# Overlapping the end of the first diffusion step with the start of the second: last-tile ordering, query and parts prefetch, bisection split, coarse search placement

A Trainium2 kernel in raw Bass, reviewed for correctness before it was run.

## The reference

~~~python
import numpy as np
import jax
import jax.numpy as jnp
def _softmax(x, axis=-1):
    return jax.nn.softmax(x, axis=axis)
def _gelu(x):
    return jax.nn.gelu(x, approximate=True)
def _silu(x):
    return jax.nn.silu(x)
def _sigmoid(x):
    return jax.nn.sigmoid(x)
def _layernorm(x, axis=-1, eps=1e-05):
    m = jnp.mean(x, axis=axis, keepdims=True)
    v = jnp.var(x, axis=axis, keepdims=True)
    return (x - m) / jnp.sqrt(v + eps)
def _scatter_add(tgt, idx, src, axis=0):
    return tgt.at[idx].add(src)
def _segment_sum(src, seg, n):
    return jax.ops.segment_sum(src, seg, n)
kernel_name = 'mk_adj_preln_d2_adj_r2_d8d229'
def setup_inputs(seed: int=0):
    np.random.seed(seed)
    _w = jnp.asarray
    def _rec_inputs():
        import jax
        import jax.numpy as jnp
        _gk = jax.random.key(seed)
        x = -0.0002928 + 1 * jax.random.normal(jax.random.fold_in(_gk, 1), (3327, 256), jnp.float32)
        _a = jax.random.bernoulli(jax.random.fold_in(_gk, 2), 0.00120228, (3327, 3327))
        _a = jnp.logical_or(_a, jnp.eye(3327, dtype=bool))
        _af = _a.astype(jnp.float32)
        adj = _af
        return (x, adj)
    x, adj = _rec_inputs()
    def _L0_gnn_setup():
        import jax, jax.numpy as jnp
        import numpy as np
        N = 4096
        F_IN = 256
        F_OUT = 256
        DENSITY = 0.01
        key = jax.random.key(seed)
        k_x, k_adj, k_w, k_b = jax.random.split(key, 4)
        input_features = jax.random.normal(k_x, (N, F_IN), dtype=jnp.float32)
        adj = (jax.random.uniform(k_adj, (N, N)) < DENSITY).astype(jnp.float32)
        idx = jnp.arange(N)
        adj = adj.at[idx, idx].set(1.0)
        W = jax.random.normal(k_w, (F_IN, F_OUT), dtype=jnp.float32) / np.sqrt(F_IN)
        b = jax.random.normal(k_b, (F_OUT,), dtype=jnp.float32) * 0.01
        return {'input_features': input_features, 'adj': adj, 'W': W, 'b': b}
    _L0_gnn_all = _L0_gnn_setup()
    _L0_gnn_in = {k: v for k, v in _L0_gnn_all.items() if k in ('W', 'b')}
    del _L0_gnn_all
    def _L1_gnn_setup():
        import jax, jax.numpy as jnp
        import numpy as np
        N, D_IN, D_ATTN, STEPS, P_NUC, TAU = (2048, 256, 64, 2, 0.9, 1.0)
        LN_EPS = 1e-05
        def _xavier(key, shape):
            fan_in, fan_out = (shape[-2], shape[-1])
            lim = np.sqrt(6.0 / (fan_in + fan_out))
            return jax.random.uniform(key, shape, jnp.float32, -lim, lim)
        def _adj_from_feats(Xa, W1, W2, W3):
            Q = Xa @ W1
            K = Xa @ W3
            logits = Q @ W2 @ K.T / TAU
            idx = jnp.argsort(-logits, axis=1)
            vals = jnp.take_along_axis(logits, idx, axis=1)
            csum = jnp.cumsum(jax.nn.softmax(vals, axis=1), axis=1)
            k_i = jnp.sum(csum < P_NUC, axis=1) + 1
            ranks = jnp.arange(logits.shape[1])[None, :]
            keep_sorted = ranks < k_i[:, None]
            inv = jnp.argsort(idx, axis=1)
            keep = jnp.take_along_axis(keep_sorted, inv, axis=1)
            masked = jnp.where(keep, logits, -jnp.inf)
            return jax.nn.softmax(masked, axis=1)
        key = jax.random.key(seed)
        ks = jax.random.split(key, 9)
        return {'X': jax.random.normal(ks[0], (N, D_IN), jnp.float32), 'S': jax.random.uniform(ks[1], (N, N), jnp.float32), 'W1': _xavier(ks[2], (D_IN, D_ATTN)), 'W2': _xavier(ks[3], (D_ATTN, D_ATTN)), 'W3': _xavier(ks[4], (D_IN, D_ATTN)), 'U1': _xavier(ks[5], (STEPS, D_IN, D_IN)), 'U2': _xavier(ks[6], (STEPS, D_IN, D_IN)), 'U3': _xavier(ks[7], (STEPS, D_IN, D_IN)), 'gamma': jnp.ones((D_IN,), jnp.float32), 'beta': jnp.zeros((D_IN,), jnp.float32)}
    _L1_gnn_all = _L1_gnn_setup()
    _L1_gnn_in = {k: v for k, v in _L1_gnn_all.items() if k in ('W1', 'W2', 'W3', 'U1', 'U2', 'U3', 'gamma', 'beta')}
    del _L1_gnn_all
    return {'x': x, 'adj': adj, 'L0_gnn_W': _L0_gnn_in['W'], 'L0_gnn_b': _L0_gnn_in['b'], 'L1_gnn_W1': _L1_gnn_in['W1'], 'L1_gnn_W2': _L1_gnn_in['W2'], 'L1_gnn_W3': _L1_gnn_in['W3'], 'L1_gnn_U1': _L1_gnn_in['U1'], 'L1_gnn_U2': _L1_gnn_in['U2'], 'L1_gnn_U3': _L1_gnn_in['U3'], 'L1_gnn_gamma': _L1_gnn_in['gamma'], 'L1_gnn_beta': _L1_gnn_in['beta']}
def reference(x, adj, L0_gnn_W, L0_gnn_b, L1_gnn_W1, L1_gnn_W2, L1_gnn_W3, L1_gnn_U1, L1_gnn_U2, L1_gnn_U3, L1_gnn_gamma, L1_gnn_beta):
    import jax
    import jax.numpy as jnp
    def _L0_gnn_ref(input_features, adj, W, b):
        import jax, jax.numpy as jnp
        import numpy as np
        N = 4096
        F_IN = 256
        F_OUT = 256
        DENSITY = 0.01
        A = (adj != 0).astype(input_features.dtype)
        hidden = input_features @ W + b
        deg = jnp.sum(A, axis=0)
        return A @ hidden / deg[:, None]
    def _L1_gnn_ref(X, S, W1, W2, W3, U1, U2, U3, gamma, beta):
        import jax, jax.numpy as jnp
        import numpy as np
        N, D_IN, D_ATTN, STEPS, P_NUC, TAU = (2048, 256, 64, 2, 0.9, 1.0)
        LN_EPS = 1e-05
        def _xavier(key, shape):
            fan_in, fan_out = (shape[-2], shape[-1])
            lim = np.sqrt(6.0 / (fan_in + fan_out))
            return jax.random.uniform(key, shape, jnp.float32, -lim, lim)
        def _adj_from_feats(Xa, W1, W2, W3):
            Q = Xa @ W1
            K = Xa @ W3
            logits = Q @ W2 @ K.T / TAU
            idx = jnp.argsort(-logits, axis=1)
            vals = jnp.take_along_axis(logits, idx, axis=1)
            csum = jnp.cumsum(jax.nn.softmax(vals, axis=1), axis=1)
            k_i = jnp.sum(csum < P_NUC, axis=1) + 1
            ranks = jnp.arange(logits.shape[1])[None, :]
            keep_sorted = ranks < k_i[:, None]
            inv = jnp.argsort(idx, axis=1)
            keep = jnp.take_along_axis(keep_sorted, inv, axis=1)
            masked = jnp.where(keep, logits, -jnp.inf)
            return jax.nn.softmax(masked, axis=1)
        n = X.shape[0]
        S = S + jnp.eye(n, dtype=X.dtype)
        Rf = S / jnp.clip(S.sum(axis=1, keepdims=True), 1e-12)
        Rb = S / jnp.clip(S.sum(axis=0), 1e-12)[:, None]
        Xf, Xb, Xa = (X, X, X)
        Z = jnp.zeros_like(X)
        for s in range(STEPS):
            A = _adj_from_feats(Xa, W1, W2, W3)
            Xf = Rf @ Xf
            Xb = Rb @ Xb
            Xa = A @ Xa
            Z = Z + (Xf @ U1[s] + Xb @ U2[s] + Xa @ U3[s])
        Y = X + Z
        mu = Y.mean(axis=-1, keepdims=True)
        var = Y.var(axis=-1, keepdims=True)
        return (Y - mu) / jnp.sqrt(var + LN_EPS) * gamma + beta
    h = jnp.maximum(_layernorm(x, axis=-1), 0.0)
    x = x + _L0_gnn_ref(h, adj, L0_gnn_W, L0_gnn_b)
    h = jnp.maximum(_layernorm(x, axis=-1), 0.0)
    x = x + _L1_gnn_ref(h, adj, L1_gnn_W1, L1_gnn_W2, L1_gnn_W3, L1_gnn_U1, L1_gnn_U2, L1_gnn_U3, L1_gnn_gamma, L1_gnn_beta)
    return x
_drawn_inputs = setup_inputs
def setup_inputs(seed=0):
    import zlib
    import numpy as np
    out = dict(_drawn_inputs(seed))
    spreads = {'L1_gnn_gamma': (1.0, 0.2), 'L1_gnn_beta': (0.0, 0.1)}
    factors = {'L0_gnn_b': 4.508}
    for name, (base, spread) in spreads.items():
        noise = np.random.default_rng([zlib.crc32(name.encode()), seed]).standard_normal(out[name].shape)
        drawn = base * np.exp(spread * noise) if base else spread * noise
        out[name] = jnp.asarray(drawn.astype(out[name].dtype))
    for name, factor in factors.items():
        out[name] = (out[name] * factor).astype(out[name].dtype)
    return out
~~~

## The kernel before

This version passed the check below.

Parts that the change does not touch are left out, as marked.

~~~python
import math
import numpy as np
import concourse.bass as bass
from concourse import mybir
class Idx:
    def __init__(self, g, off, base=0, unroll=2):
        self.g, self.off, self.base, self.unroll = g, off, base, unroll
        self.static = isinstance(g, int)
        self.t = unroll * g + off
        self.n = unroll * g + (off + base)
        self.slot = off % 2
        self.third = off % 3
        self.use = unroll // 2 * g + (off + base) // 2
        self.use_here = unroll // 2 * g + off // 2
    def __add__(self, d):
        return Idx(self.g, self.off + d, self.base, self.unroll)
    def inside(self, tiles):
        return not self.static or 0 <= self.t < tiles
    def ring(self, per, c):
        s = per * (self.off + self.base) + c
        return s % 2, per * (self.unroll // 2) * self.g + s // 2
def gnn_program(nc, x, adj, W, b, W1, W2, W3, U1, U2, U3, gamma, beta, out):
    f32, f16, i32 = mybir.dt.float32, mybir.dt.float16, mybir.dt.int32
    ALU, ACT, AX = mybir.AluOpType, mybir.ActivationFunctionType, mybir.AxisListType
    P = 128
    N, D = x.shape
    DA = W2.shape[0]
    KD = D // P
    T = -(-N // P)
    NP = T * P
    LAST = N - (T - 1) * P
    EPS = 1e-5
    SCALE = 1024.0
    NUCLEUS = 0.9
    CW = 512
    HT = T // 2
    HW = HT * P
    LCH = [(c, min(CW, HW - c)) for c in range(0, HW, CW)]
    TCH = [(c, min(7, T - c)) for c in range(0, T, 7)]
    HCH = [(c, min(8, T - c)) for c in range(0, T, 8)]
    NT, NH = len(TCH), len(HCH)
    TAKES = [(q, 0, 2, w) for q, (c, w) in enumerate(LCH[:-1])] + [(len(LCH) - 1, 0, 1, LCH[-1][1]), (len(LCH) - 1, 1, 1, N - HW - LCH[-1][0])]
    NL, NM = len(TAKES), 2 * len(LCH)
    RANGE = math.log(N / (1 - NUCLEUS)) + 0.01
    ROUGH = (0, 3)
    BISECTIONS = (4, 3)
    ACT_BISECTIONS = (3, 3)
    EARLY_BISECTIONS = (0, 3)
    AIM = (6.0, 16.0)
    CUT_AIM = (6.0, 24.0)
    VERIFIED = (0, 1)
    SEGMENTS = (8, 16)
    SORTED = (24, 40)
    WSUB = (N + 1) // 4
    MARGIN = 0.45
    MOVES = []
    for rough, fine in zip(ROUGH, BISECTIONS):
        half = RANGE / 2 ** (rough + 1) + (MARGIN if rough else 0.0)
        MOVES.append([RANGE / 2 ** (e + 2) for e in range(rough)] + [half / 2 ** (e + 1) for e in range(fine)])
    GMAX, RMAX = max(SEGMENTS), max(SORTED)
    KMAX = 2 + max(b + v for b, v in zip(BISECTIONS, VERIFIED)) + 1
    MOST = max(ACT_BISECTIONS)
    FIRST_BISECTIONS = (0, 0)
    LEVELS = [[r + f if r == 0 else 0] + [r + a] * (T - 1) for r, f, a in zip(ROUGH, FIRST_BISECTIONS, ACT_BISECTIONS)]
    def levels_before(q, t):
        return sum(LEVELS[v][w] for v in range(q + 1) for w in range(t % 3, T if v < q else t, 3))
    fill = {}
    FEW_ROUNDS = 4
    MORE_ROUNDS = 24
    ALL_ROUNDS = -(-N // 8)
    LOOKS = 3
    BIG = 2.0 ** 40
    TAKE = 6
    assert T == 2 * HT and NT == len(LCH) == 4
    links = {}
    adjT_d = nc.dram_tensor("adjT_d", [T, P, T * P], f16, kind="Internal").ap()
    q_d = nc.dram_tensor("q_d", [2, T, DA, P], f32, kind="Internal").ap()
    x1_d = nc.dram_tensor("x1_d", [P, T * D], f32, kind="Internal").ap()
    y_d = nc.dram_tensor("y_d", [T, P, D], f32, kind="Internal").ap()
    fb_d = nc.dram_tensor("fb_d", [T, P, 4 * D], f16, kind="Internal").ap()
    xa_d = nc.dram_tensor("xa_d", [T, P, D], f32, kind="Internal").ap()
    def sb(name, shape, dt):
        return nc.alloc_sbuf_tensor(name, shape, dt)
    sem_names = {}
    def sem(name):
        if name not in sem_names:
            sem_names[name] = nc.alloc_semaphore(name)
# ... lines 88 to 117 left out
    GROUPS = [(t, min(4, e - t)) for b, e in ((0, HT), (HT, T)) for t in range(b, e, 4)]
# ... lines 119 to 191 left out
    pairs = [nc.alloc_psum_tensor(f"banks{2 * i}", [P, 2 * CW], f32) for i in range(4)]
    bank = [pairs[i // 2][:, i % 2 * CW:(i % 2 + 1) * CW] for i in range(8)]
    pt_ps = [pairs[1], pairs[0]]
    def key_tiles(s, t, n):
        h = t // HT
        c = (s * HT + t - h * HT) * P
# ... lines 198 to 200 left out
    class Chain:
        def __init__(self, eng, name, base=0):
            self.eng, self.sem, self.base, self.count = eng, sem(name), base, 0
        def link(self, ins, hold=False):
            self.count += 1
            ins.then_inc(self.sem, 1)
            self.eng.wait_ge(self.sem, self.base + self.count)
            if hold:
                nc.vector.memset(tick[:, 0:1], 0.0)
# ... lines 210 to 212 left out
        def wait(self):
            self.eng.wait_ge(self.sem, self.base + self.count)
        def all_done(self):
            self.eng.wait_ge(self.sem, self.base + self.count)
            nc.vector.memset(tick[:, 0:1], 0.0)
    def inverse_deviation(dve, call, name, base, scale, t0, t1):
# ... lines 219 to 235 left out
    AHEAD = 6
# ... lines 237 to 273 left out
    OUT_GROUPS = [(t, 6) for t in range(0, T - 2, 6)]
# ... lines 275 to 281 left out
    DVE_SPLIT = [t for t in range(T) if t % 5 in (1, 3)]
    ACT_SPLIT = [t for t in range(T) if t not in DVE_SPLIT]
    def bc(v):
        return v.partition_broadcast(P)
    XH = T // 2
    with nc.Block() as block:
        @block.sync
        def _(sp):
# ... lines 290 to 298 left out
            sp.dma_start(w1_sb[:, :, :], W1.rearrange("(k p) n -> p k n", p=P)).then_inc(sem("w_loaded"), 16)
            sp.dma_start(wqk_sb[:, :, DA:2 * DA], W3.rearrange("(k p) n -> p k n", p=P)).then_inc(sem("w_loaded"), 16)
            sp.dma_start(w2_sb, W2).then_inc(sem("w_loaded"), 16)
            def body(i):
# ... lines 303 to 339 left out
        def _(act):
            act.wait_ge(sem("w1t_psum"), 1)
            nc.scalar.activation(w1t_sb[:, :, :].rearrange("p k c -> p (k c)"), bank[4][0:DA, 0:KD * P], ACT.Copy).then_inc(sem("w1t"), 1)
            act.wait_ge(sem("wq_psum"), 1)
            nc.scalar.activation(wqk_sb[:, :, 0:DA], bank[5][:, 0:KD * DA].rearrange("p (k c) -> p k c", c=DA), ACT.Copy).then_inc(sem("wq"), 1)
            act.wait_ge(sem("adj_pad"), 2)
            def body(i):
# ... lines 347 to 370 left out
            for q, t in enumerate(ACT_SPLIT):
# ... lines 372 to 375 left out
                act.wait_ge(sem("split_normed"), q + 1)
                nc.scalar.activation(parts[:, t, 0:D], xo_sb[q % 2][:, :], ACT.Copy).then_inc(sem("split_hi"), 1)
            adj_sweep(act, body)
        @block.vector
        def _(dve):
# ... lines 381 to 427 left out
            for q in range(0, len(DVE_SPLIT), 2):
# ... lines 429 to 435 left out
                for u, t in two:
                    nc.vector.scalar_tensor_tensor(out=parts[:, t, D:2 * D], in0=xf_sb[u][:, :], scalar=0.0, in1=parts[:, t, 0:D],
                                                   op0=ALU.max, op1=ALU.subtract).then_inc(sem("split_lo_v"), 1)
                dve.wait_ge(sem("split_lo_v"), q + len(two))
            adj_sweep(dve, body)
        @block.tensor
        def _(pe):
# ... lines 443 to 453 left out
            def body(i):
# ... lines 455 to 471 left out
                if i.inside(T):
                    if i.static and i.t == 0:
                        pe.wait_ge(sem("split_lo"), len(ACT_SPLIT))
                        pe.wait_ge(sem("split_lo_v"), len(DVE_SPLIT))
                    pe.wait_ge(sem2("at_ready")[i.slot], NH * (i.use + 1))
                    pe.wait_ge(sem2("agg_sum")[i.slot], i.use)
# ... lines 478 to 490 left out
    with nc.Block() as block:
        @block.sync
        def _(sp):
# ... lines 494 to 497 left out
            for g, (t0, n) in enumerate(GROUPS):
# ... lines 499 to 501 left out
                if g == 2:
                    sp.wait_ge(sem2("q_stored")[0], 16)
                    for m in range(2):
                        for h in range(2):
                            sp.dma_start(qs[m][h * DA:(h + 1) * DA, :], q_d[0, m]).then_inc(sem2("step_q_loaded")[m], 16)
            for u in range(2):
                sp.wait_ge(sem2("q_stored")[u], 16 * ((len(GROUPS) + 1 - u) // 2))
            sp.wait_ge(sem("x1_stored"), 16)
            sp.wait_ge(sem("u_loaded"), 48)
        @block.vector
        def _(dve):
# ... lines 513 to 523 left out
            for g, (t0, n) in enumerate(GROUPS):
                for t in range(t0, t0 + n):
                    dve.wait_ge(sem("hi_done"), t + 1)
                    nc.vector.scalar_tensor_tensor(out=parts[:, t, D:2 * D], in0=xa[:, t, :], scalar=SCALE,
                                                   in1=parts[:, t, 0:D], op0=ALU.mult, op1=ALU.subtract).then_inc(sem("lo_done"), 1)
                dve.wait_ge(sem("qk_psum"), g + 1)
                if g >= 2:
                    dve.wait_ge(sem2("q_stored")[g % 2], 16 * (g // 2))
                nc.vector.tensor_copy(q4[g % 2][:, 0:n * P], bank[4 + g % 2][0:DA, 0:n * P]).then_inc(sem("q_out"), 1)
                nc.vector.tensor_copy(key_tiles(0, t0, n), bank[4 + g % 2][DA:2 * DA, 0:n * P]).then_inc(sem("k_out"), 1)
        @block.gpsimd
        def _(pool):
# ... lines 536 to 541 left out
        def _(act):
            layernorm_sqrt(act, 1, 0, HT)
            act.wait_ge(sem("ln_ready"), 2)
            def turned(g):
                n = GROUPS[g][1] * P
                act.wait_ge(sem("XT_psum"), g + 1)
                if g >= 2:
                    act.wait_ge(sem("qk_psum"), g - 1)
                for c in range(KD):
                    nc.scalar.activation(xT[g % 2][:, c, 0:n], bank[2 * (g % 2) + c][:, 0:n], ACT.Copy).then_inc(sem("XT"), 1)
            for g, (t0, n) in enumerate(GROUPS):
                if t0 + n == HT:
# ... lines 554 to 564 left out
        def _(pe):
            def turn(g):
                t0, n = GROUPS[g]
                pe.wait_ge(sem("xa_done"), t0 + n)
                if g >= 2:
                    pe.wait_ge(sem("XT"), KD * (g - 1))
                for c in range(KD):
                    for t in range(n):
# ... lines 573 to 575 left out
            for g, (t0, n) in enumerate(GROUPS):
                if g + 1 < len(GROUPS):
                    turn(g + 1)
                pe.wait_ge(sem("XT"), KD * (g + 1))
                if g >= 2:
                    pe.wait_ge(sem("q_out"), g - 1)
                    pe.wait_ge(sem("k_out"), g - 1)
                for c in range(KD):
                    last = nc.tensor.matmul(bank[4 + g % 2][:, 0:n * P], wqk_sb[:, c, :], xT[g % 2][:, c, 0:n * P],
                                            start=(c == 0), stop=(c == KD - 1))
                last.then_inc(sem("qk_psum"), 1)
    def diffusion_step(s):
        first = s == 0
        AB, EARLY, SUB = ACT_BISECTIONS[s], EARLY_BISECTIONS[s], ROUGH[s]
        G, R = SEGMENTS[s], SORTED[s]
# ... lines 591 to 604 left out
        with nc.Block() as block:
            @block.sync
            def _(sp):
                def body(i):
                    j, k = i + 1, i + -1
                    if j.inside(T):
                        after(sp, "sx_psum", j + -1)
                        sp.dma_start(at[j.slot][:, :, :].rearrange("p t c -> p (t c)"), adjT_d[dyn(j)])\
                            .then_inc(S2("at_loaded")[j.slot], 16)
                    for ahead in ((2, 3) if i.static and i.t == -2 else (3,)):
                        m = i + ahead
                        if first and T <= m.t < T + 2:
                            after(sp, "negmax", m + -1)
                            sp.wait_ge(S("qo_stored"), 16 * 2)
                            for h in range(2):
                                sp.dma_start(qs[m.slot][h * DA:(h + 1) * DA, :], q_d[1, m.t - T]).then_inc(S2("q_loaded")[m.slot], 16)
                        if m.inside(T) and m.t >= 2:
                            after(sp, "negmax", m + -1)
                            for h in range(2):
                                sp.dma_start(qs[m.slot][h * DA:(h + 1) * DA, :], q_d[s, dyn(m)]).then_inc(S2("q_loaded")[m.slot], 16)
                    if not first and i.static and i.t == -2:
                        for n, u in enumerate((U1, U2, U3)):
                            sp.dma_start(u_sb[:, n, :, :], u[s].rearrange("(k p) n -> p k n", p=P)).then_inc(S("u_loaded"), 16)
                        for h in range(2):
                            hs = slice(h * T // 2, (h + 1) * T // 2)
                            sp.dma_start(parts_fb[:, hs, :], fb_d[hs].rearrange("t p c -> p t c")).then_inc(S("fb_loaded"), 16)
                        sp.dma_start(xa[:, :, :], xa_d.rearrange("t p d -> p t d")).then_inc(S("xa_loaded"), 16)
                    if not first and i.inside(T):
                        sp.wait_ge(S2("y_stored")[i.slot], 16 * i.use)
                        sp.dma_start(y_sb[i.slot][:, :], y_d[dyn(i)]).then_inc(S2("y_loaded")[i.slot], 16)
                    if first and k.inside(T):
                        sp.wait_ge(S2("xo")[k.slot], k.use + 1)
                        sp.dma_start(xa_d[dyn(k)], xo_sb[k.slot][:, :]).then_inc(S2("xo_stored")[k.slot], 16)
                        sp.wait_ge(S2("fb_lo")[k.slot], 2 * (k.use + 1))
                        sp.dma_start(fb_d[dyn(k)], fb_sb[:, :]).then_inc(S2("fb_stored")[k.slot], 16)
                        sp.wait_ge(S("qk_done"), k.n + 1)
                        sp.dma_start(q_d[1, dyn(k)], qo[:, :]).then_inc(S("qo_stored"), 16)
                    if k.inside(T) and (first or not k.static or k.t < T - 2):
                        sp.wait_ge(S2("y_done")[k.slot], k.use + 1)
                        sp.dma_start(y_d[dyn(k)], y_sb[k.slot][:, :]).then_inc(S2("y_stored")[k.slot], 16)
                    if not first and i.static and i.t == T - 1:
                        sp.wait_ge(S("logits_psum"), NM * 2 * T)
                        sp.dma_start(gamma_bc, bc(gamma)).then_inc(sem("scale_in"), 16)
                        sp.dma_start(beta_bc, bc(beta)).then_inc(sem("scale_in"), 16)
                        sp.wait_ge(S("sx_psum"), 2 * T)
                        sp.dma_start(x1_in.rearrange("p t d -> p (t d)"), x1_d).then_inc(sem("x1_in"), 16)
                        for u in range(2):
# ... lines 652 to 655 left out
                if first:
                    sp.wait_ge(S("qo_stored"), 16 * T)
                    for u in range(2):
                        sp.wait_ge(S2("xo_stored")[u], 16 * (T // 2))
                        sp.wait_ge(S2("fb_stored")[u], 16 * (T // 2))
                    for u in range(2):
                        sp.wait_ge(S2("y_stored")[u], 16 * (T // 2))
                else:
# ... lines 664 to 670 left out
                    for r0, r1 in ((0, even), (even, LAST)):
                        if r1 > r0:
                            sp.dma_start(out[(T - 1) * P + r0:(T - 1) * P + r1, :], yall[r0:r1, T - 1, :]).then_inc(sem("out_stored"), 16)
                    sp.wait_ge(sem("out_stored"), 16 * (len(OUT_GROUPS) + (3 if LAST % 16 and LAST > 16 else 2)))
            @block.gpsimd
            def _(pool):
# ... lines 677 to 719 left out
                def body(i):
# ... lines 721 to 734 left out
                    if first and k.inside(T):
                        pool.wait_ge(S2("xfb")[k.slot], 2 * (k.use + 1))
                        pool.wait_ge(S2("fb_stored")[1 - k.slot], 16 * (k + 1).use)
                        ch.add(nc.gpsimd.tensor_copy(fb_sb[:, 0:D], xf_sb[k.slot][:, :]))
                        ch.link(nc.gpsimd.tensor_scalar(xk_sb[:, :], xb_sb[k.slot][:, :], kappa[:, :], None, ALU.mult))
# ... lines 740 to 754 left out
            def _(act):
                act.wait_ge(S("search_consts"), 1)
                STEPS = ((), (0, 1), (), (2, 3), (), (4, 5)) if first else ((), (4, 5), (6, 7), (8, 9), (), (11,))
# ... lines 758 to 764 left out
                def sums(j, n):
# ... lines 766 to 776 left out
                    if not second:
                        if signs:
                            act.wait_ge(signs["sem"], signs["count"])
                        nc.scalar.activation(junk_a[:, 0:w], pb[u][:, 0:w], ACT.Relu, scale=sign, bias=t, accum_out=over[u][:, 0:1])\
                            .then_inc(S("relu_sum"), 1)
                    else:
                        relus.count += 1
                        relus.wait()
                        nc.scalar.activation(junk_a[:, 0:w], pb[u][:, 0:w], ACT.Sign, scale=sign, bias=t, accum_out=over[u][:, 1:2])\
                            .then_inc(S3("sums")[u], 1)
                        signs.update({"sem": S3("sums")[u], "count": before + e + 1})
                def body(i):
                    j, k, m = i + 1, i + -1, i + 2
                    def own_turned(k):
                        act.wait_ge(S("xoT_psum"), k.n + 1)
                        nc.scalar.activation(zt[:, 4:6, :].rearrange("p k c -> p (k c)"), bank[4][:, D:2 * D], ACT.Copy).then_inc(S("xoT"), 1)
                    def queries_keys(q):
                        act.wait_ge(S("z_psum"), q.n + 1)
                        act.wait_ge(S("qo_stored"), 16 * q.n)
                        nc.scalar.activation(qo[:, :], bank[7][0:DA, D:D + P], ACT.Copy)
                        nc.scalar.activation(key_tiles(1, q.t, 1), bank[7][DA:2 * DA, D:D + P], ACT.Copy)\
                            .then_inc(S("qk_done"), 1)
                    for c, (t0, n) in enumerate(TCH):
                        if k.inside(T):
                            sl, use = k.ring(NT, c)
                            act.wait_ge(S2("pt_psum")[sl], use + 1)
                            act.wait_ge(S2("pt_used")[sl], use)
                            nc.scalar.activation(pt[sl][:, 0:n * P], pt_ps[sl][:, 0:n * P], ACT.Copy).then_inc(S2("pt")[sl], 1)
                        if first and c == NT - 1 and (k + -1).inside(T):
                            queries_keys(k + -1)
                        if not first and c == 1 and (k + -1).inside(T):
                            y = k + -1
                            act.wait_ge(S("z_psum"), y.n + 1)
                            if not y.static or y.t > 0:
                                act.wait_ge(S("y_sum"), y.t)
                            nc.scalar.activation(z_sb, bank[7][:, 0:D], ACT.Copy).then_inc(S("z_copy"), 1)
                        if j.inside(T):
                            for n in STEPS[c]:
# ... lines 815 to 827 left out
                            if m.t > 0:
                                exponentials(m)
                            for n in range(0, 2):
                                sums(m, n)
                        if j.inside(T):
                            sums(j, 10)
                    if k.inside(T):
                        act.wait_ge(S("fbT_psum"), k.n + 1)
                        act.wait_ge(S("z_psum"), k.n)
                        nc.scalar.activation(zt[:, 0:4, :].rearrange("p k c -> p (k c)"), bank[7][:, :], ACT.Copy,
                                             scale=(1.0 / SCALE if first else 1.0)).then_inc(S("fbT"), 1)
                        if not first:
                            own_turned(k)
                    if j.inside(T):
                        for n in STEPS[NT + 1]:
                            sums(j, n)
                    if first and k.inside(T):
                        own_turned(k)
                    if first and i.t == T + 1:
                        exponentials(nxt)
                    if m.inside(T):
                        if first:
                            exponentials(m)
                        else:
                            for n in range(2, 4):
                                sums(m, n)
                    if i.inside(T):
                        act.wait_ge(S("sx_psum"), i.n + 1)
                        if first:
                            for n, sc in enumerate((rinv, cinv)):
# ... lines 858 to 869 left out
            def _(dve):
                K = 2 + BISECTIONS[s]
# ... lines 872 to 885 left out
                def search(i):
# ... lines 887 to 892 left out
                        dve.sem_inc(S("p_ready"), 1)
                    dve.wait_ge(S("p_ready"), i.n + 1)
                    main = ch
                    AB = ACT_BISECTIONS[s]
                    if i.static and i.t == 0:
                        AB = FIRST_BISECTIONS[s]
                    for e in range(AB, BISECTIONS[s]):
                        if e < ACT_BISECTIONS[s]:
                            ch = Chain(dve, "step_fill", base=sum(fill.values()))
                        else:
                            ch = main
                        ch.link(nc.vector.scalar_tensor_tensor(out=below[:, 0:N], in0=p, scalar=th[:, 2 + e:3 + e], in1=p,
                                                               op0=ALU.is_ge, op1=ALU.mult, accum_out=ms[:, 2 + e:3 + e]))
                        if e < BISECTIONS[s] - 1:
                            d = MOVES[s][SUB + e]
                            up, down = math.exp(d), math.exp(-d)
                            ch.link(nc.vector.tensor_scalar(factor[:, :], ms[:, 2 + e:3 + e], tg, up - down, ALU.is_ge, ALU.mult))
                            ch.link(nc.vector.scalar_tensor_tensor(out=th[:, 3 + e:4 + e], in0=factor[:, :], scalar=down,
                                                                   in1=th[:, 2 + e:3 + e], op0=ALU.add, op1=ALU.mult))
                        if e < ACT_BISECTIONS[s]:
                            fill[s, e] = ch.count
                    ch = main
                    def bracket(K):
                        t, m = th[:, 0:K], ms[:, 0:K]
                        nc.vector.tensor_scalar(least[:, 0, 0:K], m, tg, BIG, ALU.is_ge, ALU.mult)
                        nc.vector.tensor_scalar(least[:, 1, 0:K], m, tg, BIG, ALU.is_lt, ALU.mult)
                        nc.vector.scalar_tensor_tensor(out=most[:, 0, 0:K], in0=m, scalar=tg, in1=t, op0=ALU.is_ge, op1=ALU.mult)
# ... lines 920 to 1043 left out
                def add_z(k):
                    if not k.inside(T):
                        return
                    if first:
                        dve.wait_ge(S("z_psum"), k.n + 1)
                        dve.wait_ge(S("qk_done"), k.n + 1)
                        dve.wait_ge(S2("y_stored")[k.slot], 16 * k.use)
                        nc.vector.tensor_tensor(y_sb[k.slot][:, :], bank[7][:, 0:D], xa[:, k.t, :], ALU.add).then_inc(S2("y_done")[k.slot], 1)
                    else:
                        dve.wait_ge(S("y_sum"), k.t + 1)
                        nc.vector.bn_stats(stats[:, k.t, :], y_sb[k.slot][:, :]).then_inc(S2("y_done")[k.slot], 1)
                def take_logits(j, c0, c1):
                    if not j.inside(T):
                        return
# ... lines 1058 to 1067 left out
                    if c1 < NL:
                        return
                    dve.wait_ge(S("logits_free"), NL * (j.n + 1))
                    nc.vector.tensor_reduce(negmax[j.third][:, :], mine, AX.X, ALU.max, negate=True).then_inc(S("negmax"), 1)
                def a_round(ch, tg):
# ... lines 1073 to 1116 left out
                def finish(t0, t1):
# ... lines 1118 to 1123 left out
                    for h, (u0, n) in enumerate(OUT_GROUPS if t0 == 0 else [(t0, t1 - t0)]):
                        if t0 == 0:
                            dve.wait_ge(sem("y_in"), 16 * len(OUT_GROUPS))
                        for t in range(u0, u0 + n):
                            y = y_sb[t % 2][:, :] if t0 else yall[:, t, :]
# ... lines 1129 to 1132 left out
                        for t in range(u0, u0 + n):
                            nc.vector.scalar_tensor_tensor(out=yall[:, t, :], in0=yall[:, t, :], scalar=ly[:, t, :], in1=x1_in[:, t, :],
                                                           op0=ALU.mult, op1=ALU.add).then_inc(sem("out_done"), 1)
                def coarse_search(j):
                    ch = Chain(dve, "step_coarse")
                    p, t, lim = pb[j.third][:, 0:WSUB], rough_t[j.third], over[j.third][:, 5:6]
# ... lines 1139 to 1150 left out
                def body(i):
                    if i.inside(T):
                        settle(i, search(i))
                    else:
                        if first or i.t > -2:
                            take_logits(i + 2, 0, NL)
                        spread(i + -1)
                        add_z(i + -2)
                        if first and i.t == T:
                            take_logits(nxt, 0, 3)
                        if first and i.t == T + 1:
                            take_logits(nxt, 3, NL)
                            coarse_search(nxt)
                    if not first and i.static and i.t == T - 1:
                        for u in range(2):
                            dve.wait_ge(S2("y_done")[u], T - 1)
                        finish(0, T - 2)
                step_sweep(dve, body)
                if not first:
# ... lines 1170 to 1173 left out
            def _(pe):
                def logits(j, first_pair, end):
                    pe.wait_ge(S2("q_loaded")[j.slot], 32 * (j.use + 1))
                    before, k = j + -1, j + -3
                    for c, (c0, w) in list(enumerate(LCH))[first_pair:end]:
                        if c >= 2:
                            pe.wait_ge(S("logits_free"), NL * j.n + c - 1)
                        else:
                            if before.inside(T):
                                pe.wait_ge(S("logits_free"), NL * before.n + (3, NL)[c])
                            if k.inside(T):
                                sl, use = k.ring(NT, NT - 2 + c)
                                pe.wait_ge(S2("pt")[sl], use + 1)
                        for h in range(2):
                            r = slice(h * DA, (h + 1) * DA)
                            nc.tensor.matmul(pt_ps[c % 2][:, h * CW:h * CW + w], qs[j.slot][r, :], keys[r, s * HW + c0:s * HW + c0 + w],
                                             start=True, stop=True).then_inc(S("logits_psum"), 1)
                def logits_ahead(c):
                    last, (c0, w) = Idx(0, T - 1, 0, 6), LCH[c]
                    pe.wait_ge(S2("q_loaded")[nxt.slot], 32 * (nxt.use + 1))
                    pe.wait_ge(S("qk_done"), T if c == len(LCH) - 1 else T - 1)
                    pe.wait_ge(S("logits_free"), NL * T + max(0, c - 1))
                    if c < 2:
                        sl, use = last.ring(NT, NT - 2 + c)
                        pe.wait_ge(S2("pt")[sl], use + 1)
                    for h in range(2):
                        r = slice(h * DA, (h + 1) * DA)
                        nc.tensor.matmul(pt_ps[c % 2][:, h * CW:h * CW + w], qs[nxt.slot][r, :], keys[r, HW + c0:HW + c0 + w],
                                         start=True, stop=True).then_inc(S("logits_psum"), 1)
                def count_flags(i, n):
                    pe.wait_ge(S("unsettled"), LOOKS * i.n + n + 1)
                    nc.tensor.matmul(bank[0][0:1, n:n + 1], unsettled[:, :], ones8[:, 0:1], start=True, stop=True)\
                        .then_inc(S("any_psum"), 1)
                def turn_own(k):
                    pe.wait_ge(S2("xo")[k.slot], k.use + 1)
                    pe.wait_ge(S("xoT"), k.n)
                    for c in range(KD):
                        last = nc.tensor.transpose(bank[4][:, D + c * P:D + (c + 1) * P], xo_sb[k.slot][:, c * P:(c + 1) * P], ident[:, :])
                    last.then_inc(S("xoT_psum"), 1)
                def times_u(q0, q1):
                    for q in range(q0, q1):
                        last = nc.tensor.matmul(bank[7][:, 0:D], zt[:, q, :], u_sb[:, q // KD, q % KD, :], start=(q == 0), stop=(q == 5))
                    return last
                def rest_of_z(k):
                    pe.wait_ge(S("xoT"), k.n + 1)
                    last = times_u(4, 6)
                    if first:
                        for c in range(KD):
                            last = nc.tensor.matmul(bank[7][:, D:D + P], wqk_sb[:, c, :], zt[:, 4 + c, :], start=(c == 0), stop=(c == KD - 1))
                    last.then_inc(S("z_psum"), 1)
                def body(i):
                    k, m = i + -1, i + 2
                    if first and not k.inside(T) and (k + -1).inside(T):
                        rest_of_z(k + -1)
                    if k.inside(T):
                        p = pb[k.third]
                        count_flags(k, 1)
                        count_flags(k, 2)
                        pe.wait_ge(S("masked"), k.n + 1)
                        pe.wait_ge(S("search"), links[s] * (k.t + 1) + sum(links[q] for q in range(s)) * T)
                        pe.wait_ge(S("p_pad"), 3)
                        def transposes(c):
# ... lines 1236 to 1238 left out
                            if c < 2 and i.inside(T + -1):
                                pe.wait_ge(S("logits_free"), NL * (i + 1).n + (3, NL)[c])
                            for t in range(n):
                                last = nc.tensor.transpose(pt_ps[sl][:, t * P:(t + 1) * P], p[:, (t0 + t) * P:(t0 + t + 1) * P], ident[:, :])
# ... lines 1243 to 1255 left out
                        pe.wait_ge(S2("xo")[1 - k.slot], (k + 1).use)
                        for c in range(NT):
                            if c + 1 < NT:
                                transposes(c + 1)
                            if first and c == 0 and (k + -1).inside(T):
                                rest_of_z(k + -1)
                            if c >= 2 and m.inside(T):
                                logits(m, c - 2, c - 1)
                            if first and i.t == T and c >= 2:
                                logits_ahead(c - 2)
                            product(c)
                    if first and i.t == T:
                        logits_ahead(2)
                    if m.inside(T) and (first or m.t > 0):
                        logits(m, 2 if k.inside(T) else 0, len(LCH))
                    if k.inside(T):
                        pe.wait_ge(S2("xfb")[k.slot], 2 * (k.use + 1))
                        if first:
                            pe.wait_ge(S2("y_done")[1 - k.slot], (k + 1).use)
                        elif not k.static or k.t > 0:
                            pe.wait_ge(S("z_copy"), k.t)
                        if first:
                            pe.wait_ge(S("qk_done"), k.n)
                        for n, src in enumerate((xf_sb, xb_sb)):
                            for c in range(KD):
                                q = n * KD + c
                                last = nc.tensor.transpose(bank[7][:, q * P:(q + 1) * P], src[k.slot][:, c * P:(c + 1) * P], ident[:, :])
                        last.then_inc(S("fbT_psum"), 1)
                        if not first and not i.inside(T):
                            turn_own(k)
                    if i.inside(T):
                        if not first:
                            pe.wait_ge(S("fb_loaded"), 32)
                        pe.wait_ge(S2("st_ready")[i.slot], i.use + 1)
                        pe.wait_ge(S2("xfb")[1 - i.slot], 2 * (i + 1).use)
                        PARTS = 1 if first else 2
                        for n in range(PARTS):
                            if n == 1 and k.inside(T):
                                turn_own(k)
                            for t in range(T):
                                if n == 1 and t == T // 2:
                                    count_flags(i, 0)
                                mov = parts[:, t, :] if first else parts_fb[:, t, n * 2 * D:(n + 1) * 2 * D]
                                last = nc.tensor.matmul(bank[5][:, :], at[i.slot][:, t, :], mov, start=(n == 0 and t == 0),
                                                        stop=(n == PARTS - 1 and t == T - 1))
                        last.then_inc(S("sx_psum"), 1)
                        if first:
                            count_flags(i, 0)
                    if k.inside(T):
                        if first:
                            turn_own(k)
                        pe.wait_ge(S("fbT"), k.n + 1)
                        times_u(0, 4)
                        if not first:
                            rest_of_z(k)
                step_sweep(pe, body)
                if first:
                    logits_ahead(len(LCH) - 1)
    diffusion_step(0)
    diffusion_step(1)
_INS = ["x", "adj", "L0_gnn_W", "L0_gnn_b", "L1_gnn_W1", "L1_gnn_W2", "L1_gnn_W3",
        "L1_gnn_U1", "L1_gnn_U2", "L1_gnn_U3", "L1_gnn_gamma", "L1_gnn_beta"]
def kernel(**inputs):
    import numpy as _np
# ... lines 1320 to 1324 left out
    for name in _INS:
        a = _np.ascontiguousarray(inputs[name])
        arrays[f"in_{name}_dram"] = a
        args.append(nc.dram_tensor(f"in_{name}_dram", a.shape, _mybir.dt.from_np(a.dtype), kind="ExternalInput").ap())
    o = nc.dram_tensor("out_0_dram", inputs["x"].shape, _mybir.dt.float32, kind="ExternalOutput").ap()
# ... lines 1330 to 1333 left out
~~~

## The change

The change shortens the seam between the two diffusion steps. For the last tile of step 0, the query/key projection runs before the `U` products, with its own semaphores `qk_psum` and `k_done`, so the last chunk of step 1's first logits can start earlier. Most of `parts_fb` is loaded at the end of step 0, step 1 fetches queries one tile further ahead, and the coarse search for step 1's first tile moves into step 1. The last tile of step 0 also moves one bisection level from ScalarE to VectorE.

~~~diff
--- before.py
+++ after.py
@@ -61,8 +61,9 @@
     KMAX = 2 + max(b + v for b, v in zip(BISECTIONS, VERIFIED)) + 1
     MOST = max(ACT_BISECTIONS)
     FIRST_BISECTIONS = (0, 0)
     LEVELS = [[r + f if r == 0 else 0] + [r + a] * (T - 1) for r, f, a in zip(ROUGH, FIRST_BISECTIONS, ACT_BISECTIONS)]
+    LEVELS[0][T - 1] = LAST_BISECTIONS = 2
     def levels_before(q, t):
         return sum(LEVELS[v][w] for v in range(q + 1) for w in range(t % 3, T if v < q else t, 3))
     fill = {}
     FEW_ROUNDS = 4
@@ -610,9 +611,9 @@
                     if j.inside(T):
                         after(sp, "sx_psum", j + -1)
                         sp.dma_start(at[j.slot][:, :, :].rearrange("p t c -> p (t c)"), adjT_d[dyn(j)])\
                             .then_inc(S2("at_loaded")[j.slot], 16)
-                    for ahead in ((2, 3) if i.static and i.t == -2 else (3,)):
+                    for ahead in ((2, 3) if first and i.t == -2 else (3, 4) if i.t == -2 else (3,) if first else (4,)):
                         m = i + ahead
                         if first and T <= m.t < T + 2:
                             after(sp, "negmax", m + -1)
                             sp.wait_ge(S("qo_stored"), 16 * 2)
@@ -624,15 +625,19 @@
                                 sp.dma_start(qs[m.slot][h * DA:(h + 1) * DA, :], q_d[s, dyn(m)]).then_inc(S2("q_loaded")[m.slot], 16)
                     if not first and i.static and i.t == -2:
                         for n, u in enumerate((U1, U2, U3)):
                             sp.dma_start(u_sb[:, n, :, :], u[s].rearrange("(k p) n -> p k n", p=P)).then_inc(S("u_loaded"), 16)
-                        for h in range(2):
-                            hs = slice(h * T // 2, (h + 1) * T // 2)
-                            sp.dma_start(parts_fb[:, hs, :], fb_d[hs].rearrange("t p c -> p t c")).then_inc(S("fb_loaded"), 16)
+                        sp.dma_start(parts_fb[:, T - 1, :], fb_d[T - 1]).then_inc(S("fb_loaded"), 16)
                         sp.dma_start(xa[:, :, :], xa_d.rearrange("t p d -> p t d")).then_inc(S("xa_loaded"), 16)
                     if not first and i.inside(T):
                         sp.wait_ge(S2("y_stored")[i.slot], 16 * i.use)
                         sp.dma_start(y_sb[i.slot][:, :], y_d[dyn(i)]).then_inc(S2("y_loaded")[i.slot], 16)
+                    if first and i.t == T:
+                        sp.wait_ge(S("sx_psum"), T)
+                        for u in range(2):
+                            sp.wait_ge(S2("fb_stored")[u], 16 * (T // 2 - u))
+                        for hs in (slice(0, HT), slice(HT, T - 1)):
+                            sp.dma_start(parts_fb[:, hs, :], fb_d[hs].rearrange("t p c -> p t c")).then_inc(S("fb_loaded"), 16)
                     if first and k.inside(T):
                         sp.wait_ge(S2("xo")[k.slot], k.use + 1)
                         sp.dma_start(xa_d[dyn(k)], xo_sb[k.slot][:, :]).then_inc(S2("xo_stored")[k.slot], 16)
                         sp.wait_ge(S2("fb_lo")[k.slot], 2 * (k.use + 1))
@@ -790,20 +795,19 @@
                     def own_turned(k):
                         act.wait_ge(S("xoT_psum"), k.n + 1)
                         nc.scalar.activation(zt[:, 4:6, :].rearrange("p k c -> p (k c)"), bank[4][:, D:2 * D], ACT.Copy).then_inc(S("xoT"), 1)
                     def queries_keys(q):
-                        act.wait_ge(S("z_psum"), q.n + 1)
+                        act.wait_ge(S("qk_psum"), q.n + 1)
+                        nc.scalar.activation(key_tiles(1, q.t, 1), bank[7][DA:2 * DA, D:D + P], ACT.Copy).then_inc(S("k_done"), 1)
                         act.wait_ge(S("qo_stored"), 16 * q.n)
-                        nc.scalar.activation(qo[:, :], bank[7][0:DA, D:D + P], ACT.Copy)
-                        nc.scalar.activation(key_tiles(1, q.t, 1), bank[7][DA:2 * DA, D:D + P], ACT.Copy)\
-                            .then_inc(S("qk_done"), 1)
+                        nc.scalar.activation(qo[:, :], bank[7][0:DA, D:D + P], ACT.Copy).then_inc(S("qk_done"), 1)
                     for c, (t0, n) in enumerate(TCH):
                         if k.inside(T):
                             sl, use = k.ring(NT, c)
                             act.wait_ge(S2("pt_psum")[sl], use + 1)
                             act.wait_ge(S2("pt_used")[sl], use)
                             nc.scalar.activation(pt[sl][:, 0:n * P], pt_ps[sl][:, 0:n * P], ACT.Copy).then_inc(S2("pt")[sl], 1)
-                        if first and c == NT - 1 and (k + -1).inside(T):
+                        if first and c == NT - 1 and (k + -1).inside(T) and k.t < T:
                             queries_keys(k + -1)
                         if not first and c == 1 and (k + -1).inside(T):
                             y = k + -1
                             act.wait_ge(S("z_psum"), y.n + 1)
@@ -830,8 +834,10 @@
                             for n in range(0, 2):
                                 sums(m, n)
                         if j.inside(T):
                             sums(j, 10)
+                    if first and k.t == T - 1:
+                        own_turned(k)
                     if k.inside(T):
                         act.wait_ge(S("fbT_psum"), k.n + 1)
                         act.wait_ge(S("z_psum"), k.n)
                         nc.scalar.activation(zt[:, 0:4, :].rearrange("p k c -> p (k c)"), bank[7][:, :], ACT.Copy,
@@ -840,10 +846,12 @@
                             own_turned(k)
                     if j.inside(T):
                         for n in STEPS[NT + 1]:
                             sums(j, n)
-                    if first and k.inside(T):
+                    if first and k.inside(T) and k.t < T - 1:
                         own_turned(k)
+                    if first and k.t == T - 1:
+                        queries_keys(k)
                     if first and i.t == T + 1:
                         exponentials(nxt)
                     if m.inside(T):
                         if first:
@@ -895,8 +903,10 @@
                     main = ch
                     AB = ACT_BISECTIONS[s]
                     if i.static and i.t == 0:
                         AB = FIRST_BISECTIONS[s]
+                    if first and i.t == T - 1:
+                        AB = LAST_BISECTIONS
                     for e in range(AB, BISECTIONS[s]):
                         if e < ACT_BISECTIONS[s]:
                             ch = Chain(dve, "step_fill", base=sum(fill.values()))
                         else:
@@ -909,9 +919,9 @@
                             ch.link(nc.vector.tensor_scalar(factor[:, :], ms[:, 2 + e:3 + e], tg, up - down, ALU.is_ge, ALU.mult))
                             ch.link(nc.vector.scalar_tensor_tensor(out=th[:, 3 + e:4 + e], in0=factor[:, :], scalar=down,
                                                                    in1=th[:, 2 + e:3 + e], op0=ALU.add, op1=ALU.mult))
                         if e < ACT_BISECTIONS[s]:
-                            fill[s, e] = ch.count
+                            fill[s, i.t, e] = ch.count
                     ch = main
                     def bracket(K):
                         t, m = th[:, 0:K], ms[:, 0:K]
                         nc.vector.tensor_scalar(least[:, 0, 0:K], m, tg, BIG, ALU.is_ge, ALU.mult)
@@ -1153,15 +1163,16 @@
                         settle(i, search(i))
                     else:
                         if first or i.t > -2:
                             take_logits(i + 2, 0, NL)
+                        if not first and i.t == -2:
+                            coarse_search(i + 2)
                         spread(i + -1)
+                        if first and i.t == T + 1:
+                            take_logits(nxt, 3, NL)
                         add_z(i + -2)
                         if first and i.t == T:
                             take_logits(nxt, 0, 3)
-                        if first and i.t == T + 1:
-                            take_logits(nxt, 3, NL)
-                            coarse_search(nxt)
                     if not first and i.static and i.t == T - 1:
                         for u in range(2):
                             dve.wait_ge(S2("y_done")[u], T - 1)
                         finish(0, T - 2)
@@ -1190,9 +1201,9 @@
                                              start=True, stop=True).then_inc(S("logits_psum"), 1)
                 def logits_ahead(c):
                     last, (c0, w) = Idx(0, T - 1, 0, 6), LCH[c]
                     pe.wait_ge(S2("q_loaded")[nxt.slot], 32 * (nxt.use + 1))
-                    pe.wait_ge(S("qk_done"), T if c == len(LCH) - 1 else T - 1)
+                    pe.wait_ge(S("k_done"), T if c == len(LCH) - 1 else T - 1)
                     pe.wait_ge(S("logits_free"), NL * T + max(0, c - 1))
                     if c < 2:
                         sl, use = last.ring(NT, NT - 2 + c)
                         pe.wait_ge(S2("pt")[sl], use + 1)
@@ -1213,19 +1224,18 @@
                 def times_u(q0, q1):
                     for q in range(q0, q1):
                         last = nc.tensor.matmul(bank[7][:, 0:D], zt[:, q, :], u_sb[:, q // KD, q % KD, :], start=(q == 0), stop=(q == 5))
                     return last
+                def queries_keys(k):
+                    pe.wait_ge(S("xoT"), k.n + 1)
+                    for c in range(KD):
+                        last = nc.tensor.matmul(bank[7][:, D:D + P], wqk_sb[:, c, :], zt[:, 4 + c, :], start=(c == 0), stop=(c == KD - 1))
+                    last.then_inc(S("qk_psum"), 1)
                 def rest_of_z(k):
                     pe.wait_ge(S("xoT"), k.n + 1)
-                    last = times_u(4, 6)
-                    if first:
-                        for c in range(KD):
-                            last = nc.tensor.matmul(bank[7][:, D:D + P], wqk_sb[:, c, :], zt[:, 4 + c, :], start=(c == 0), stop=(c == KD - 1))
-                    last.then_inc(S("z_psum"), 1)
+                    times_u(4, 6).then_inc(S("z_psum"), 1)
                 def body(i):
                     k, m = i + -1, i + 2
-                    if first and not k.inside(T) and (k + -1).inside(T):
-                        rest_of_z(k + -1)
                     if k.inside(T):
                         p = pb[k.third]
                         count_flags(k, 1)
                         count_flags(k, 2)
@@ -1258,8 +1268,9 @@
                             if c + 1 < NT:
                                 transposes(c + 1)
                             if first and c == 0 and (k + -1).inside(T):
                                 rest_of_z(k + -1)
+                                queries_keys(k + -1)
                             if c >= 2 and m.inside(T):
                                 logits(m, c - 2, c - 1)
                             if first and i.t == T and c >= 2:
                                 logits_ahead(c - 2)
@@ -1275,8 +1286,10 @@
                         elif not k.static or k.t > 0:
                             pe.wait_ge(S("z_copy"), k.t)
                         if first:
                             pe.wait_ge(S("qk_done"), k.n)
+                        if first and k.t == T - 1:
+                            turn_own(k)
                         for n, src in enumerate((xf_sb, xb_sb)):
                             for c in range(KD):
                                 q = n * KD + c
                                 last = nc.tensor.transpose(bank[7][:, q * P:(q + 1) * P], src[k.slot][:, c * P:(c + 1) * P], ident[:, :])
@@ -1284,9 +1297,9 @@
                         if not first and not i.inside(T):
                             turn_own(k)
                     if i.inside(T):
                         if not first:
-                            pe.wait_ge(S("fb_loaded"), 32)
+                            pe.wait_ge(S("fb_loaded"), 48)
                         pe.wait_ge(S2("st_ready")[i.slot], i.use + 1)
                         pe.wait_ge(S2("xfb")[1 - i.slot], 2 * (i + 1).use)
                         PARTS = 1 if first else 2
                         for n in range(PARTS):
@@ -1301,17 +1314,22 @@
                         last.then_inc(S("sx_psum"), 1)
                         if first:
                             count_flags(i, 0)
                     if k.inside(T):
-                        if first:
+                        if first and k.t < T - 1:
                             turn_own(k)
+                        if first and k.t == T - 1:
+                            pe.wait_ge(S("fbT"), k.n + 1)
+                            queries_keys(k)
+                            logits_ahead(len(LCH) - 1)
+                            pe.wait_ge(S("qk_done"), T)
                         pe.wait_ge(S("fbT"), k.n + 1)
                         times_u(0, 4)
+                        if first and k.t == T - 1:
+                            rest_of_z(k)
                         if not first:
                             rest_of_z(k)
                 step_sweep(pe, body)
-                if first:
-                    logits_ahead(len(LCH) - 1)
     diffusion_step(0)
     diffusion_step(1)
 _INS = ["x", "adj", "L0_gnn_W", "L0_gnn_b", "L1_gnn_W1", "L1_gnn_W2", "L1_gnn_W3",
         "L1_gnn_U1", "L1_gnn_U2", "L1_gnn_U3", "L1_gnn_gamma", "L1_gnn_beta"]
~~~

## The check

The check is the build for the chip, then a run in the instruction-level simulator with its race detector on. The run must end, and the outputs must be finite and agree with the reference within bounds. The ways it can end:

A. it passes
B. a data race: two accesses to the same memory (SBUF, PSUM or DRAM) that nothing orders, a PSUM bank conflict among them
C. a semaphore race: a wait that different increments can meet, or an increment or clear that is not ordered with a wait and can change what the wait sees
D. deadlock or hang: instructions wait on each other for ever, whether the build finds the cycle, the simulator stops, or the run times out
E. NaN or inf turns up in an output or on the way
F. wrong values: finite, but they differ from the reference by more than the check allows
G. a read of memory that was never written or still holds another tile's data, or an access out of bounds
H. the build refuses the kernel: no space, an operand or instruction that the hardware rules do not allow, or a check of the builder such as low-precision accumulation
I. the chip stops the program with an error

## The review, before the run

Sizes: N=3327, T=26, HT=13, NT=4, NL=5. The last tile is k=25, handled in body i=26. `i.t` and `levels_before` are used as plain integers, so the sweep is taken to be fully static.

**Tail of step 0, bank 7.**
- PE in body 26 runs `rest_of_z(24)` and `queries_keys(24)`, then `turn_own(25)`, the four fb transposes, `queries_keys(25)`, `logits_ahead(3)`, the wait `qk_done >= T`, `times_u(0, 4)` and `rest_of_z(25)`.
- ACT runs `queries_keys(24)`, `own_turned(25)`, the fbT copy and `queries_keys(25)`. The two orders agree, so no cycle forms.
- The key copy increments `k_done` before it waits for `qo_stored` at 16*25. SP supplies that count in iteration 25, after `qk_done` 25.
- `times_u` overwrites bank 7 only after `qk_done` 26, so both ACT reads are finished.
- DVE `add_z(25)` waits for `z_psum` 26 and `qk_done` 26.
- The removed `rest_of_z` at i=27 is replaced exactly once. `k.t < T` skips the matching ACT call.

**Written-bits.** The Trainium skill's PSUM page says a starting matmul clears the bits of its whole bank. Here the q/k group finishes before `times_u` starts for tile 25. For other tiles the U group finishes before the q/k group starts. No open group is cut.

**`zt` and bank 4.** `own_turned(25)` writes `zt[:, 4:6]` after `xoT_psum` 26. PE raises that after its reads for tile 24. `turn_own` keeps its waits on `xo` and `xoT`.

**Keys.** Chunks 0 to 2 of `logits_ahead` read columns 1664 to 3199. Tile 25's keys occupy 3200 to 3327, so `k_done >= T - 1` is enough for those chunks. Chunk 3 waits for T, and for `logits_free` at NL*T+2 before it reuses `pt_ps[1]`.

**DVE at i=27.** `take_logits(nxt, 3, NL)` now precedes `add_z(25)`. PE issues those logits before z, so the order is consistent.

**`parts_fb`.**
- Step 0 loads tiles 0..24 after `sx_psum` T and `fb_stored` at 16*13 and 16*12. Those counts cover every store of the even tiles 0..24 and the odd tiles 1..23.
- Tile 25 is loaded in step 1, after step 0's final `fb_stored` waits.
- Three DMAs give 48, which is what PE waits for. Completion may cross the block, as the tile T+1 query load already does.
- The remaining risk is another step-0 buffer aliased under `parts_fb`. The wait on `sx_psum` covers `parts`. The allocation lines are not shown.

**Query prefetch in step 1.**
- i=-2 loads tile 2. i=-1..21 load tiles 3..25, each once.
- Tile m waits until the negmax of tile m-2 is done, so SP in iteration i depends on DVE body i.
- That body needs queries i+2, loaded in SP iteration i-2, and `at` i, loaded in iteration i-1. There is no cycle.
- A slot's next increments cannot arrive before the previous tile's wait on `q_loaded`.

**Bisection split.**
- Tile 25 takes two ACT levels. VectorE then does e=2 on `step_fill` and e=3 on the main chain, so `links` per tile is unchanged.
- Step 0's tile 0 leaves `fill` at 9. Tile 25 adds 3 under its own key, and step 1 starts from 12. The old key would have overwritten an entry and lost counts.
- `levels_before(1, 1)` becomes 8*3+2=26.

**Coarse search.** `i + 2` at i=-2 should match `nxt` in third and n. It runs once, so `step_coarse` with base 0 holds. Its results stay on DVE, which also raises `p_ready` in `search`, apparently for tile 0.

**Names and numerics.** `S("qk_psum")` appears to be prefixed, as `step_q_loaded` shows, so it should not meet the earlier `qk_psum`. The bisection aims at the same mass on either engine, though ScalarE's part is a Relu sum and a Sign sum and VectorE sums `p` directly where it is at or above the threshold.

**Least trust.** The left-out ACT and GpSimd code must take its level count, its `p_ready` increment and the base of `relu_sum` from `LEVELS`. A remaining `ACT_BISECTIONS` there could hang. The existing zero-level first tile and the generic `LEVELS` formula suggest it already handles varying counts.

Chances: A 0.75, B 0.08, C 0.03, D 0.07, E 0.01, F 0.03, G 0.01, H 0.02, I 0.00.
Forecast: A.

## The result

The version passed the check. It also gave the right result on a Trainium2 chip.

## An earlier try

An earlier version of this change failed with a data race:

~~~text
PsumBankConflict: PSUM bank conflict (core 0): PE WRITE(banks6) and the earlier Activation READ(banks6) both use PSUM bank 7, partitions 0-31, and nothing orders them: the earlier instruction is Activation instruction #618 and engine PE is only synchronized with Activation instructions through #617. Two engines may not access one 2048-byte PSUM bank within the same 32-partition quadrant at the same time, reads included and whether or not their bytes overlap (here partitions 0-63 on Activation and 0-127 on PE): the bank is one single-ported RAM per partition and the hardware does not arbitrate. On trn2 the NEFF runs to completion and NRT reports TRAINIUM_NC_ERROR_TYPE_PSUM_COLLISION (NRT_EXEC_COMPLETED_WITH_ERR, code 1004), a colliding read can return corrupted data and a colliding Activation or DVE write is mostly dropped; measured for every pairing of a PE write, an Activation read or write and a DVE read or write in one block, clean across quadrants and across banks. Order the two with a semaphore wait, or put them on different banks. (neuron-cc's scheduler fences such pairs, in a pass concourse does not run; Tile serializes the accesses to each PSUM bank.)
[cut]
~~~

From that version to this one:

~~~diff
--- before.py
+++ after.py
@@ -1315,18 +1315,19 @@
                         if first:
                             count_flags(i, 0)
                     if k.inside(T):
                         if first and k.t < T - 1:
                             turn_own(k)
                         if first and k.t == T - 1:
                             pe.wait_ge(S("fbT"), k.n + 1)
                             queries_keys(k)
                             logits_ahead(len(LCH) - 1)
+                            pe.wait_ge(S("qk_done"), T)
                         pe.wait_ge(S("fbT"), k.n + 1)
                         times_u(0, 4)
                         if first and k.t == T - 1:
                             rest_of_z(k)
                         if not first:
                             rest_of_z(k)
                 step_sweep(pe, body)
     diffusion_step(0)
     diffusion_step(1)
~~~

## Which parts matter

Each of these was run through the same check:

- the change without its part at lines 635 to 805 (from `if first and k.inside(T):`) of the kernel before: deadlocked ("DeadlockException: Deadlock detected! / simulate(): machine quiescent with 8 timeline(s) still parked — deadlock: /   core 0 I-11466: parked on SemWait { wait: SyncWait { sync_type: semaphore, id: 212, ant_name: Some("step_logits_psum"), wait_mode: sem_ge_imm, wait_value: Some(210), wait_reg: None }, receive_overhead_ns: 7 }")

## Why

With N=3327 there are T=26 tiles, and the last tile of step 0, tile 25, is `k` in trip i=26. One wait separates this version from the earlier try that failed, and it guards bank 7.

**Bank 7 after the last projection.** For tile 25 PE runs `queries_keys(k)`, `logits_ahead(len(LCH) - 1)`, `pe.wait_ge(S("qk_done"), T)`, then `times_u(0, 4)`. ACT empties the projection in two copies: keys first, raising `k_done`, then queries, raising `qk_done`.

Of these two semaphores the last `logits_ahead` waits for `k_done` alone, so it covers the key copy and not the query copy. The earlier try lacked the `qk_done` wait and failed there: PE was "only synchronized with Activation instructions through #617" and nothing ordered its write after the read by #618. The printed "partitions 0-63 on Activation" match `bank[7][0:DA, D:D + P]`, the query copy. `logits_ahead` writes `pt_ps`, so `times_u` is PE's next bank-7 write. It writes columns 0:D and the copy reads D:D+P. Those columns are disjoint, but the bank is shared, and that is enough for a conflict.

Other tiles need no such line. Their next bank-7 write is the fb transposes, behind `pe.wait_ge(S("qk_done"), k.n)`.

**The new wait does not close a cycle.** The query copy waits for `qo_stored` at 16*25. SP issues the 25th store, tile 24, in its trip 25 after `qk_done` 25, which does not depend on tile 25's projection. The key copy stands before that wait, so `k_done` does not depend on the store.

**DVE in bank 7.** `queries_keys` follows `rest_of_z` for earlier tiles, so `z_psum` alone would let `add_z` read while PE writes the projection. `dve.wait_ge(S("qk_done"), k.n + 1)` holds it back.

**Written bits.** By the Trainium skill's PSUM page, a starting matmul clears the bits of the whole bank in the quadrants it writes. `queries_keys` never falls between `times_u(0, 4)` and `times_u(4, 6)` of one tile. Placed there, it would make the later products overwrite the partial sum (not run).

**The new semaphores need both sides.** The run without the part at lines 635 to 805 loses ACT's `k_done` increments, the only ones there are. In trip 26, at c=2, PE calls `logits_ahead(0)`. Its wait for `k_done` at 25 comes before its matmuls. NM is 8, so 26 tiles give 208 `logits_psum` increments, and the two halves of that chunk give 209 and 210. The printed timeline is parked on exactly 210, which fits DVE's `take_logits(nxt, 0, 3)`; its wait line is left out above. DVE waits for PE, and PE waits for an increment that no longer exists.

That part also held the step-0 `parts_fb` loads. Without them `fb_loaded` would end at 16 against a wait for 48, but the run stopped in step 0 and says nothing on this.

**`parts_fb`.** SP waits for `sx_psum` T and for `fb_stored` 16*13 and 16*12, which covers every store of tiles 0 to 24. Tile 25 is loaded in step 1, after step 0's closing waits. Including it in the early slice would read `fb_d[25]` before its store (not run).

**The `fill` key.** Tile 0 of step 0 leaves `fill` at 9, and tile 25 adds 3, giving 12. Under the old key, tile 25's entry would replace tile 0's. Step 1 would start from 9, and its first three waits would already be met (not run).

**Not settled.** The query prefetch, the coarse-search move and ACT's use of `LEVELS` rest on the passing run; no run isolates them, and some of their code is left out.

## On a chip

The version also gave the right result on a Trainium2 chip. By the skill's PSUM page, a collision needs the two accesses to overlap in time, and reads near the edge of the overlap can be wrong with no error raised. A right chip result alone would therefore be weaker evidence for bank 7 than the simulator's ordering check; nothing shown measures the time gained.

## The review in hindsight

The forecast was right. The step that decided it is "`times_u` overwrites bank 7 only after `qk_done` 26, so both ACT reads are finished", and the earlier try shows that this wait is indispensable.

The review passed over that place in one line. It did not say that `logits_ahead`'s new `k_done` wait covers only the key copy, which is why a separate `qk_done` wait is needed. "Overwrites" is also loose, since the two column ranges are disjoint and only the bank is shared.

Its place of least trust, ACT's level counts in left-out code, was a fair choice, but the seam in bank 7 was where the earlier try broke. The `fill` count of 9 then 12 was worked out correctly.

## What to carry to other kernels

When one completion semaphore is split in two so that a consumer can start earlier, list every later access, read or write, that another engine makes to the same PSUM bank and check which half each one waits for. The early half does not cover the late reader. Disjoint columns do not help: within one 32-partition quadrant the bank is the unit. When a wait moves to a new semaphore, check that its producer moved too, because a missing increment leaves every engine behind it parked.
